# A change to a kernel

A Trainium2 kernel in raw Bass. Each change is traced through the code before it is run; then its result is given, and at the end why.

## The inputs

From the reference program:

~~~python
kernel_name = 'mk_hybrid_d1_jaxref_r8_5ee010'
~~~

The reference program's inputs, by name, type and shape:

~~~text
L0_attn_a_tokens: float32 [8, 256, 128]
L0_attn_a_Wq: float32 [128, 256]
L0_attn_a_Wkv: float32 [128, 1280]
L0_attn_a_Wout: float32 [1024, 128]
L0_attn_b_W: float32 [32, 128]
L0_attn_b_b: float32 [32]
L0_ffn_gate_w: float32 [32, 128]
L0_ffn_expert_gate: float32 [32, 64, 128]
L0_ffn_expert_up: float32 [32, 64, 128]
L0_ffn_expert_down: float32 [32, 128, 64]
L0_ffn_shared_gate_w: float32 [64, 128]
L0_ffn_shared_up_w: float32 [64, 128]
L0_ffn_shared_down_w: float32 [128, 64]
~~~

## The kernel

This version passes the check below. Parts that the changes do not touch are left out, as marked.

~~~python
from contextlib import ExitStack
import numpy as np
import concourse.bass as bass
from concourse import mybir
F32 = mybir.dt.float32
F32R = mybir.dt.float32r
I32 = mybir.dt.int32
ALU = mybir.AluOpType
ACT = mybir.ActivationFunctionType
AX = mybir.AxisListType
P = 128
B, L, D = 8, 256, 128
T = B * L
NT = T // P
H, DK, DV = 16, 16, 64
SLOT = 32
HG = P // SLOT
NG = H // HG
NS = B * NG
E, I, TOPK, NGRP, TOPG = 32, 64, 8, 8, 4
# ... lines 21 to 32 left out
NORM_EPS = 1e-12
BW = P + K
NQ = NG // 2 + 1
WQ_G, WK_G = (0, 1, 4, 5), (2, 3)
W_V = 2 * NQ * P
WA = W_V + H * DV
FIRST_WEIGHTS = (("in_wv0", slice(W_V, W_V + 512)), ("in_wv1", slice(W_V + 512, WA)), ("in_wq0", slice(0, 4 * P)),
                 ("in_wq1", slice(4 * P, W_V)))
# ... lines 41 to 51 left out
class Sems:
    def __init__(self, ctx, nc, names):
        self.by_name = {n: ctx.enter_context(nc.semaphore(n)) for n in names.split()}
    def __call__(self, name):
        return self.by_name[name]
class Turns:
# ... lines 58 to 60 left out
    def add(self, bank, *job):
        self.count[bank] += 1
        self.at[job] = (bank, self.count[bank])
def attention_turns(turns):
    order = [("xT", 0)]
    def coming(n, *names):
# ... lines 67 to 74 stand in the diff
        order += coming(n, ("g", n, 0), ("g", n, 2), ("g", n, 1)) + [("nb", n)]
        order += coming(n, ("v", n, 0, 0), ("v", n, 0, 1)) + [("nt", n)] + ([("px", 0)] if b == B - 2 else [])
        order += coming(n, ("v", n, 1, 0), ("v", n, 1, 1)) + late(r, ("y", r, 0))
        if b == B - 1:
            order += [("pc", 0), ("y", r, 1), ("ft", q), ("F", q, 0), ("F", q, 1)]
            break
        order += coming(n + 1, ("xT", n + 1)) + late(q, ("ft", q)) + late(r, ("y", r, 1))
        order += ([("pl", 0)] if b == B - 2 else []) + late(q, ("F", q, 0), ("F", q, 1))
    for k, job in enumerate(order):
        turns.add((W0, W1, W2)[k % 3], *job)
    r, q = B - 2, B - 1
    for bank, job in ((W0, ("F", r, 2)), (W1, ("F", r, 3)), (W2, ("nb", B + 1)), (W0, ("y", r, 0)), (W1, ("nt", B + 1)),
                      (W0, ("y", r, 1)), (W1, ("ft", q))):
        turns.add(bank, *job)
    for k, job in enumerate([("F", q, g) for g in range(NG)] + [("y", q, 0), ("y", q, 1)]):
        turns.add((W0, W1)[k % 2], *job)
def expert_turns(turns):
    for u in range(NU + 1):
        if u + 1 < NU:
            turns.add(MB, "px", u + 1)
            turns.add(MB, "pl", u + 1)
            if u == 0:
                turns.add(MB, "pt", u + 1)
        if u:
            turns.add(MB, "fo", u - 1)
        if 2 <= u < NC + 2:
            turns.add(W1, "mx", u - 2)
            turns.add(W1, "ml", u - 2)
        if u and u + 1 < NU:
            turns.add(W1, "pt", u + 1)
        if 2 <= u < NC + 2:
            turns.add(W1, "mb", u - 2)
            turns.add(MB, "mu", u - 2)
            turns.add(W1, "mo", u - 2)
        if u == NU:
            turns.add(W1, "fo_b", NU - 1)
        if u + 1 < NU:
            turns.add(MB, "pc", u + 1)
# ... lines 113 to 117 left out
    at, last = {}, {}
# ... lines 119 to 128 left out
def hybrid_layer(nc, x_in, wa_in, wo_in, wb_in, bb_in, gw_in, wf_in, sd_in, band, wdram, out):
# ... lines 130 to 133 left out
    with ExitStack() as ctx:
        def sb(name, shape, dt=F32):
            return ctx.enter_context(nc.sbuf_tensor(name, shape, dt))
        X = sb("X", [P, NT * D])
        ident = sb("ident", [P, P])
# ... lines 139 to 145 stand in the diff
        rowg = sb("rowg", [P, 1])
        sel = sb("sel", [P, 2, P], F32R)
        Fpad = sb("Fpad", [P, 2, P])
        wout = sb("wout", [P, H * DV // P, D])
        wfh = sb("wfh", [P, WF + P], F32R)
# ... lines 151 to 156 left out
        stats = sb("stats", [P, CT, 6])
        mv = sb("mv", [P, CT, 2])
        ve = sb("ve", [P, CT])
        rstd = sb("rstd", [P, CT])
# ... lines 161 to 180 left out
        wfs = sb("wfs", [P, STAGES, PC])
        lT = sb("lT", [P, P])
        wTs = sb("wTs", [P, P])
        unread = sb("unread", [P, 1])
        PS = ctx.enter_context(nc.psum_tensor("PS", [P, 8, 512], F32))
# ... lines 186 to 192 stand in the diff
        M = Sems(ctx, nc, "m_stats m_mv m_ve m_nm m_rstd m_sh m_xn m_mx m_ls m_e m_es m_er m_w m_put m_get m_bs2")
        fin_out = ctx.enter_context(nc.semaphore("out_written"))
        def full(*job):
            bank, k = turns.at[job]
            return Z(f"full{bank}"), k
        def freed(*job):
            bank, k = turns.at[job]
            return Z(f"free{bank}"), k
# ... lines 201 to 204 left out
        with ExitStack() as att:
            def ab(name, shape, dt=F32):
                return att.enter_context(nc.sbuf_tensor(name, shape, dt))
            wah = ab("wah", [P, WA], F32R)
            wal = ab("wal", [P, WA], F32R)
            xTh = ab("xTh", [P, L], F32R)
            xTl = ab("xTl", [P, L], F32R)
            sqv = ab("sqv", [P, H * DV])
            qs = ab("qs", [P, 2, L])
            sqq = ab("sqq", [P, 2, L])
            sqk = ab("sqk", [P, 2 * L])
            v = ab("v", [P, 2, 2, H * DV])
            qk = ab("qk", [P, 2, NQ, 2 * L])
            rl = ab("rl", [P, 2, 2, 2 * L])
            aT = ab("aT", [P, 2, HG, 2 * L])
            Osb = ab("Osb", [P, 2, NG, 2 * L])
            sqO = ab("sqO", [P, NG, 2 * L])
            OTs = ab("OTs", [P, NG, 2 * L])
            n2T = ab("n2T", [P, L])
            n2 = ab("n2", [P, 2, 2, H, 2])
            nv = ab("nv", [P, 2, 2, H])
            nm = ab("nm", [P, 2, 2 * H])
            rr = ab("rr", [P, 3, 2, 2 * H])
            vi = ab("vi", [P, 2, H])
            vc = ab("vc", [P, 2, H])
            n2o = ab("n2o", [P, 2, H])
            sr = ab("sr", [P, 2, H])
            nn = ab("nn", [P, 2, H, 2])
            nmx = ab("nmx", [P, 2, H])
            rec = ab("rec", [P, 2, H])
            f1 = ab("f1", [P, 2, H])
            th = ab("th", [P, 2, H])
            ff = ab("ff", [P, 2, H])
            FT = ab("FT", [P, L], F32R)
            xnA = ab("xnA", [P, 2, P])
            stA = ab("stA", [P, 2, 6])
# ... lines 241 to 246 stand in the diff
                return rest.enter_context(nc.sbuf_tensor(name, shape, dt))
            wbc0 = rb("wbc0", [P, NE, CH])
            sil = rb("sil", [P, 2, CH])
            hb = rb("hb", [P, RING, CH])
            hh = rb("hh", [P, RING, CH], F32R)
# ... lines 252 to 276 left out
        block = ctx.enter_context(nc.Block())
# ... lines 278 to 303 left out
        def _(sp):
# ... lines 305 to 325 left out
            def spread_weights(u):
                sp.wait_ge(*freed("pc", u))
# ... lines 328 to 333 left out
                if u == 0:
                    sp.wait_ge(*full("v", B - 1, 1, 1))
                    sp.wait_ge(A("n2v"), 2 * B)
                if u == 1:
                    sp.wait_ge(*freed("y", B - 1, 1))
# ... lines 339 to 346 left out
            def store(c):
                sp.wait_ge(*freed("fo", NC + c))
# ... lines 349 to 356 left out
            sp.wait_ge(*freed("fo", NU - 1))
# ... lines 358 to 361 left out
        def _(pool):
# ... lines 363 to 371 left out
            def inverse_deviation(r):
                pool.wait_ge(A("mv"), 2 * (r + 1))
                after(pool, A("xn"), 2 * r)
                g.tensor_scalar(veA[:, :], mvA[:, :, 1], LN_EPS, None, ALU.add).then_inc(A("ve"), 1)
                pool.wait_ge(A("ve"), r + 1)
                g.tensor_tensor(rsA[:, :], veA[:, :], half[:, 1:2].to_broadcast([P, 2]), ALU.pow).then_inc(A("rstd"), 1)
            g.memset(zero[:, :], 0.0).then_inc(cs("zero"), 1)
            g.memset(gs[:, :, NGRP:], -9.0).then_inc(cs("sel1"), 1)
# ... lines 380 to 386 stand in the diff
            def value_scales(n, t):
                pool.wait_ge(A("nv"), 2 * n + t + 1)
                after(pool, A("vp"), 2 * n)
                g.tensor_tensor(vi[:, t, :], nv[:, n % 2, t, :], half[:, 1:2].to_broadcast([P, H]),
                                ALU.pow).then_inc(A("vi"), 1)
                pool.wait_ge(A("vi"), 2 * n + t + 1)
# ... lines 393 to 403 stand in the diff
                vt = v[:, n % 2, t, :].rearrange("p (h d) -> p h d", d=DV)
                g.tensor_tensor(vt, vt, vc[:, t, :].unsqueeze(2).to_broadcast([P, H, DV]), ALU.mult).then_inc(A("vp"), 1)
            def output_norms(q):
                pool.wait_ge(*gathered(q))
                g.tensor_tensor(sr[:, :, :], n2o[:, :, :], half[:, 0:1].unsqueeze(2).to_broadcast([P, 2, H]),
# ... lines 409 to 414 stand in the diff
                pool.wait_ge(*gathered(q))
                signal = A("sr") if it else A("sr_half")
                g.tensor_tensor(sr[:, it, :], n2o[:, it, :], half[:, 0:1].to_broadcast([P, H]), ALU.pow).then_inc(signal, 1)
            def last_output_scales():
                q = B - 1
# ... lines 420 to 422 left out
                g.tensor_tensor(by_groups(nn[:, :, :, 0]), by_groups(sr[:, :, :]), query_norms(q), ALU.mult).then_inc(A("n"), 1)
            def prep_deviation(u):
                pool.wait_ge(F("p_mv"), CT * (u + 1))
                after(pool, F("p_xn"), CT * u)
                g.tensor_scalar(ve[:, :], mv[:, :, 1], LN_EPS, None, ALU.add).then_inc(F("p_ve"), 1)
                g.tensor_scalar(nmean[:, :], mv[:, :, 0], -1.0, None, ALU.mult).then_inc(F("p_nm"), 1)
                pool.wait_ge(F("p_ve"), u + 1)
                g.tensor_tensor(rstd[:, :], ve[:, :], half[:, 1:2].to_broadcast([P, CT]), ALU.pow).then_inc(F("p_rstd"), 1)
                pool.wait_ge(F("p_nm"), u + 1)
                pool.wait_ge(F("p_rstd"), u + 1)
                g.tensor_tensor(shift[:, :], nmean[:, :], rstd[:, :], ALU.mult).then_inc(F("p_sh"), 1)
            def prep_low(u):
                pool.wait_ge(*freed("px", u))
                g.tensor_tensor(fxl[u % 2][:, :], x32[:, :], fxh[u % 2][:, :].bitcast(F32), ALU.subtract).then_inc(F("p_xl"), 1)
            def first_powers(t):
                pool.wait_ge(A("nv"), t + 1)
                g.tensor_tensor(vi[:, t, :], nv[:, 0, t, :], half[:, 1:2].to_broadcast([P, H]),
                                ALU.pow).then_inc(A("vi"), 1)
            for k, (name, cols) in enumerate(FIRST_WEIGHTS[2:]):
                pool.wait_ge(ld(name), 16)
# ... lines 443 to 449 stand in the diff
            pool.wait_ge(A("vi"), 2)
            g.tensor_tensor(by_group(vc, 1), by_group(vi, 1), key_norms(0, 1), ALU.mult).then_inc(A("vc"), 2)
            scale_values(0, 1)
# ... lines 453 to 470 stand in the diff
            def mix_deviation(c):
                pool.wait_ge(M("m_mv"), CT * (c + 1))
                after(pool, M("m_xn"), CT * c)
                g.tensor_scalar(mve[:, :], mmv[:, :, 1], LN_EPS, None, ALU.add).then_inc(M("m_ve"), 1)
                g.tensor_scalar(mnmean[:, :], mmv[:, :, 0], -1.0, None, ALU.mult).then_inc(M("m_nm"), 1)
# ... lines 476 to 479 left out
                g.tensor_tensor(mshift[:, :], mnmean[:, :], mrstd[:, :], ALU.mult).then_inc(M("m_sh"), 1)
# ... lines 481 to 486 left out
            for u in range(NU):
                for p in range(NE if u < NU - 1 else NE - 1):
# ... lines 489 to 499 left out
                    if p == 14 and u + 2 < NU:
                        prep_deviation(u + 2)
        @block.scalar
        def _(act):
# ... lines 504 to 512 left out
            def tokens_high(n):
                act.wait_ge(*full("xT", n))
                if n:
                    act.wait_ge(*full("g", n - 1, NQ - 1))
                s.activation(xTh[:, :], PS[:, bank_of("xT", n), 0:L], ACT.Copy).then_inc(A("xTh"), 1)
            def keep_values(n, t, k):
                act.wait_ge(*full("v", n, t, k))
                after(act, A("av"), NG * (n - 1))
                s.activation(v[:, n % 2, t, k * 512:(k + 1) * 512], PS[:, bank_of("v", n, t, k), :],
                             ACT.Copy).then_inc(free_of("v", n, t, k), 1)
            def square_values(n, t):
                act.wait_ge(*freed("v", n, t, 0))
                act.wait_ge(*freed("v", n, t, 1))
                after(act, A("n2v"), 2 * n + t)
                s.activation(sqv[:, :], v[:, n % 2, t, :], ACT.Square).then_inc(A("sqv"), 1)
# ... lines 528 to 533 stand in the diff
                act.wait_ge(*full("nb", n - 1))
                s.activation(sqk[:, :], qk[:, n % 2, 1, :], ACT.Square).then_inc(A("sqk"), 1)
            def relu_half(i, f):
                act.wait_ge(A("S"), 2 * i + f + 1)
                after(act, A("a"), 2 * (i - 1) + f + 1)
                s.activation(rl[:, f, :, :], PS[:, S0 + 2 * f:S0 + 2 * f + 2, :], ACT.Relu).then_inc(A("relu"), 1)
            def relu(i):
# ... lines 541 to 543 left out
            def keep_output(i):
                b, g = divmod(i, NG)
                act.wait_ge(A("av"), i + 1)
                if b >= 2:
                    act.wait_ge(*freed("F", b - 2, g))
                s.activation(Osb[:, b % 2, g, :], PS[:, O0, :], ACT.Copy).then_inc(A("Oc"), 1)
                if b >= 1:
                    act.wait_ge(*outputs_summed(b - 1))
                s.activation(sqO[:, g, :], PS[:, O0, :], ACT.Square).then_inc(A("sqO"), 1)
            def keep_norms(n):
                act.wait_ge(*full("nb", n))
                if n:
                    act.wait_ge(*full("nt", n - 1))
                s.activation(n2T[:, :], PS[:, bank_of("nb", n), 0:L], ACT.Copy).then_inc(free_of("nb", n), 1)
            def keep_factors(q):
# ... lines 559 to 561 left out
                s.activation(FT[:, :], PS[:, bank_of("ft", q), 0:L], ACT.Copy).then_inc(free_of("ft", q), 1)
# ... lines 563 to 568 left out
            def prep_normalise(u, tiles=range(CT)):
# ... lines 570 to 572 left out
                for t in tiles:
                    s.activation(xnp[:, t, :], Xt((u % NC) * CT + t), ACT.Identity, bias=shift[:, t:t + 1],
                                 scale=rstd[:, t:t + 1]).then_inc(F("p_xn"), 1)
# ... lines 576 to 587 left out
            def prep_scores(u):
                act.wait_ge(*full("pt", u))
                s.activation(th0[:, :], PS[:, bank_of("pt", u), 0:P], ACT.Tanh, scale=0.5).then_inc(free_of("pt", u), 1)
                act.wait_ge(*freed("pt", u))
# ... lines 592 to 594 left out
                act.wait_ge(*full("pc", u))
                after(act, F("wput"), 16 * CT * u)
                s.activation(wTs[:, :], PS[:, bank_of("pc", u), 0:P], ACT.Copy).then_inc(free_of("pc", u), 1)
            tokens_high(0)
            keep_values(0, 0, 0)
            keep_values(0, 0, 1)
# ... lines 601 to 613 stand in the diff
                relu_half(NG * b + 1, 0)
                if more:
                    keep_group(n, 0)
                relu_half(NG * b + 1, 1)
                if last:
                    prep_scores(0)
                if more:
                    keep_group(n, 2)
                    keep_group(n, 1)
                    square_keys(n)
                keep_output(NG * b)
                if last:
                    keep_norms(n)
# ... lines 627 to 629 left out
                if more:
                    keep_norms(n)
# ... lines 632 to 643 left out
                relu(NG * b + 3)
# ... lines 645 to 773 left out
            act.wait_ge(*freed("fo_b", NU - 1))
# ... lines 775 to 777 left out
        def _(dve):
            v_ = nc.vector
            dve.wait_ge(cs("rid"), 1)
            v_.tensor_scalar(rowm[:, :], rowid[:, :], HG - 1, None, ALU.bitwise_and).then_inc(cs("rm"), 1)
# ... lines 782 to 784 left out
            v_.tensor_scalar(rowh[:, :], rowid[:, :], P - DK, None, ALU.bitwise_and).then_inc(cs("rh"), 1)
            dve.wait_ge(cs("rh"), 1)
            v_.tensor_copy(rowg[:, :], rowh[:, :]).then_inc(cs("rg"), 1)
            for m in range(HG):
                v_.tensor_scalar(sel[:, m // 2, (m % 2) * DV:(m % 2 + 1) * DV], rowf[:, 0:1].to_broadcast([P, DV]), float(m), None,
                                 ALU.is_equal).then_inc(cs("sel"), 1)
            def token_stats(r):
                if r == 1:
                    dve.wait_ge(ld("in_x1"), 16)
                if r == 2:
                    dve.wait_ge(ld("in_x"), 16)
                for t in range(2):
                    v_.bn_stats(stA[:, t, :], Xt(2 * r + t)).then_inc(A("stats"), 1)
                after(dve, A("rstd"), r)
                dve.wait_ge(A("stats"), 2 * (r + 1))
                for t in range(2):
                    v_.bn_aggr(mvA[:, t, :], stA[:, t, :]).then_inc(A("mv"), 1)
            def normalise(r):
                dve.wait_ge(A("rstd"), r + 1)
                if r:
                    dve.wait_ge(*full("xT", r - 1))
                for t in range(2):
                    v_.tensor_scalar(xnA[:, t, :], Xt(2 * r + t), mvA[:, t, 0:1], rsA[:, t:t + 1],
                                     ALU.subtract, ALU.mult).then_inc(A("xn"), 1)
            def tokens_low(n):
                dve.wait_ge(A("xTh"), n + 1)
                v_.tensor_tensor(xTl[:, :], PS[:, bank_of("xT", n), 0:L], xTh[:, :].bitcast(F32),
                                 ALU.subtract).then_inc(free_of("xT", n), 1)
# ... lines 813 to 823 stand in the diff
                    dve.wait_ge(cs("floors"), 2)
                v_.tensor_reduce(n2[:, n % 2, t, :, 0], sqv[:, :].rearrange("p (h d) -> p h d", d=DV),
# ... lines 826 to 846 stand in the diff
                for f in range(2):
                    dve.wait_ge(A("relu"), 2 * i + f + 1)
                    after(dve, A("av"), i - 1)
                    v_.scalar_tensor_tensor(aT[:, i % 2, 2 * f:2 * f + 2, :], PS[:, S0 + 2 * f:S0 + 2 * f + 2, :], 0.0,
                                            rl[:, f, :, :], ALU.max, ALU.mult).then_inc(A("a"), 1)
            def gather_norms(q):
                n = q + 2
                dve.wait_ge(*full("nt", n))
                after(dve, A("sr"), q)
                n2i = PS[:, bank_of("nt", n), 0:2 * P].rearrange("p (i c x) -> p i c x", i=2, c=NG)
                done = A("n2o") if n < B else free_of("nt", n)
                v_.tensor_copy(by_groups(n2o[:, :, :]), n2i[:, :, :, 0:HG]).then_inc(done, 1)
            def output_factors(q):
# ... lines 860 to 862 left out
                v_.reciprocal(rec[:, :, :], nmx[:, :, :]).then_inc(A("rec"), 1)
                dve.wait_ge(A("rec"), q + 1)
                v_.tensor_tensor(by_groups(f1[:, :, :]), by_groups(rec[:, :, :]), query_norms(q), ALU.mult).then_inc(A("f1"), 1)
                dve.wait_ge(A("f1"), q + 1)
                dve.wait_ge(A("th"), q + 1)
                v_.tensor_tensor(ff[:, :, :], f1[:, :, :], th[:, :, :], ALU.mult).then_inc(A("ff"), 1)
# ... lines 869 to 873 left out
                high, low = slots[:, :, :, 0:HG], slots[:, :, :, HG:2 * HG]
# ... lines 875 to 877 left out
            def scale_output(q, g):
# ... lines 879 to 881 left out
                dve.wait_ge(A("Oc"), NG * q + g + 1)
                v_.tensor_tensor(OTs[:, g, :], Osb[:, q % 2, g, :], PS[:, bank_of("F", q, g), :],
                                 ALU.mult).then_inc(free_of("F", q, g), 1)
            def add_attention(q, it):
                dve.wait_ge(*full("y", q, it))
                v_.tensor_tensor(Xt(2 * q + it), Xt(2 * q + it), PS[:, bank_of("y", q, it), 0:P], ALU.add).then_inc(
# ... lines 888 to 892 left out
            def prep_stats(u):
                if u < NC:
                    dve.wait_ge(*freed("y", 2 * u + 1, 1))
                else:
                    dve.wait_ge(*freed("mo", u - NC))
                for t in range(CT):
                    v_.bn_stats(stats[:, t, :], Xt((u % NC) * CT + t)).then_inc(F("p_stats"), 1)
                after(dve, F("p_sh"), u)
                dve.wait_ge(F("p_stats"), CT * (u + 1))
                for t in range(CT):
                    v_.bn_aggr(mv[:, t, :], stats[:, t, :]).then_inc(F("p_mv"), 1)
            def group_scores(u):
                dve.wait_ge(F("p_sc"), u + 1)
                v_.tensor_reduce(gs[:, :, 0:NGRP], sc[:, :].rearrange("p (t g e) -> p t g e", t=CT, e=EPG), AX.X,
                                 ALU.add).then_inc(F("p_gs"), 1)
# ... lines 908 to 916 left out
            def mask_scores(u):
# ... lines 918 to 921 left out
                v_.tensor_tensor(ms[:, :, :].rearrange("p t (g e) -> p (t g) e", e=EPG),
                                 sc[:, :].rearrange("p (g e) -> p g e", e=EPG),
                                 gsel[:, :].unsqueeze(2).to_broadcast([P, CT * NGRP, EPG]), ALU.mult).then_inc(F("p_ms"), 1)
# ... lines 925 to 927 left out
            def choose_experts(u):
# ... lines 929 to 931 left out
                v_.tensor_reduce(ws[:, :], m8[:, :, :], AX.X, ALU.add).then_inc(F("p_ws"), 1)
            def combine(u):
# ... lines 934 to 936 left out
                v_.reciprocal(winv[:, :], ws[:, :]).then_inc(F("p_winv"), 1)
# ... lines 938 to 941 left out
                v_.scalar_tensor_tensor(comb[:, :, :], winv[:, :].unsqueeze(2).to_broadcast([P, CT, E]), 1e12, wsel[:, :, :],
                                        ALU.min, ALU.mult).then_inc(F("p_comb"), 1)
            dve.wait_ge(cs("ind0"), 1)
            for s in range(2):
                for par in range(2):
                    v_.memset(ind[par * DV:(par + 1) * DV, s, 2 * s + par:2 * s + par + 1], 1.0).then_inc(cs("ind"), 1)
            v_.memset(wfl[I:P, WSD:WSD + P].bitcast(F32), 0.0).then_inc(cs("sdz"), 1)
            dve.wait_ge(ld("in_x0"), 16)
            token_stats(0)
            normalise(0)
# ... lines 952 to 955 left out
            def first_scale_values():
                dve.wait_ge(A("vi"), 1)
                dve.wait_ge(A("rr"), 1)
                v_.tensor_tensor(by_group(vc, 0), by_group(vi, 0), key_norms(0, 0), ALU.mult).then_inc(A("vc0"), 1)
                dve.wait_ge(A("vc0"), 1)
                dve.wait_ge(A("sqv"), 1)
                vt = v[:, 0, 0, :].rearrange("p (h d) -> p h d", d=DV)
                v_.tensor_tensor(vt, vt, vc[:, 0, :].unsqueeze(2).to_broadcast([P, H, DV]), ALU.mult).then_inc(A("vp"), 1)
# ... lines 964 to 979 stand in the diff
            dve.wait_ge(cs("fpad"), 1)
            for b in range(B):
                n, q, r = b + 1, b - 1, b - 2
                more, last = n < B, b == B - 1
                if r >= 0:
                    scale_output(r, 2)
                    scale_output(r, 3)
                if n + 1 < B:
                    token_stats(n + 1)
# ... lines 989 to 996 stand in the diff
                    mask_scores(0)
# ... lines 998 to 1003 stand in the diff
                if last:
                    choose_experts(0)
                    combine(0)
                    add_attention(r, 0)
                elif b:
                    gather_norms(q)
                if more:
                    pair_norms(n)
# ... lines 1012 to 1040 left out
            def hidden(u, p):
                n = pair(u, p)
                dve.wait_ge(F("silu"), n + 1)
                if p < NE:
                    bank = up_bank[u, p][0]
                    dve.wait_ge(F("U"), u * NE + p + 1)
                    v_.tensor_tensor(PS[:, bank, :], sil[:, n % 2, :], PS[:, bank, :], ALU.mult).then_inc(F("t"), 1)
# ... lines 1048 to 1051 left out
                    v_.tensor_tensor(hb[:, n % RING, :], PS[:, bank, :], wbc[u % 2][:, p, :], ALU.mult).then_inc(F("h"), 1)
                else:
                    after(dve, *low_of(n - RING))
                    v_.tensor_tensor(hb[0:I, n % RING, :], sil[0:I, n % 2, :], PS[I:P, G0 + n % 2, :],
                                     ALU.mult).then_inc(F("h"), 1)
# ... lines 1057 to 1060 left out
            def add_experts(u):
                c = u % NC
                dve.wait_ge(*full("fo", u))
                v_.tensor_tensor(Xt(c * CT, CT), Xt(c * CT, CT), PS[:, bank_of("fo", u), :], ALU.add).then_inc(
                    free_of("fo", u), 1)
            def mix_stats(c):
                dve.wait_ge(*freed("fo", c))
# ... lines 1068 to 1073 left out
            def mix_logits(c):
                dve.wait_ge(*full("ml", c))
                v_.tensor_tensor(lb[:, :, :], PS[:, bank_of("ml", c), 0:CT * K].rearrange("p (t k) -> p t k", t=CT),
                                 bb[:, :].unsqueeze(1).to_broadcast([P, CT, K]), ALU.add).then_inc(free_of("ml", c), 1)
                dve.wait_ge(*freed("ml", c))
# ... lines 1079 to 1083 left out
            def mix_weights(c):
                dve.wait_ge(M("m_e"), c + 1)
                v_.tensor_reduce(es[:, :], ee[:, :, :], AX.X, ALU.add).then_inc(M("m_es"), 1)
                dve.wait_ge(M("m_es"), c + 1)
                v_.reciprocal(er[:, :], es[:, :]).then_inc(M("m_er"), 1)
                dve.wait_ge(M("m_er"), c + 1)
                after(dve, M("m_put"), 16 * CT * (c - 1))
                v_.tensor_tensor(wS[:, c % 2, :, :], ee[:, :, :], er[:, :].unsqueeze(2).to_broadcast([P, CT, K]),
                                 ALU.mult).then_inc(M("m_w"), 1)
# ... lines 1093 to 1098 left out
            def add_mix(c):
                dve.wait_ge(*full("mo", c))
                v_.tensor_tensor(Xt(c * CT, CT), Xt(c * CT, CT), PS[:, bank_of("mo", c), :], ALU.add).then_inc(
# ... lines 1102 to 1160 left out
            v_.tensor_tensor(Xt(NT - CT, h), Xt(NT - CT, h), PS[:, bank_of("fo", NU - 1), 0:h * P], ALU.add).then_inc(
                free_of("fo", NU - 1), 1)
            dve.wait_ge(*full("fo_b", NU - 1))
            v_.tensor_tensor(Xt(NT - h, h), Xt(NT - h, h), PS[:, bank_of("fo_b", NU - 1), 0:h * P], ALU.add).then_inc(
                free_of("fo_b", NU - 1), 1)
        @block.tensor
        def _(pe):
            def mm(o, w, m, start, stop):
                return nc.tensor.matmul(o, w, m, start=start, stop=stop)
# ... lines 1170 to 1180 left out
            def transpose_tokens(n):
                pe.wait_ge(A("xn"), 2 * (n + 1))
# ... lines 1183 to 1192 left out
            def group(n, j):
                bank, done = turn("g", n, j)
                for part in range(2):
                    cols = slice((2 * j + part) * P, (2 * j + part + 1) * P)
                    last = split3(PS[:, bank, part * L:(part + 1) * L], wah[:, cols], wal[:, cols],
                                  xTh[:, :], xTl[:, :])
                last.then_inc(done, 1)
            def score(i):
                if i >= NS:
                    return
                b, g = divmod(i, NG)
                jq, q0, k0 = WQ_G[g] // 2, WQ_G[g] % 2 * L, g // 2 * L
                pe.wait_ge(*freed("g", b, jq))
                pe.wait_ge(*freed("g", b, 1))
                after(pe, A("a"), 2 * i)
                for jt in range(2):
                    for s in range(HG):
                        rows = slice(SLOT * s, SLOT * (s + 1))
                        last = mm(PS[:, S0 + s, jt * L:(jt + 1) * L], qk[rows, b % 2, 1, k0 + jt * P:k0 + (jt + 1) * P],
                                  qk[rows, b % 2, jq, q0:q0 + L], True, True)
                        if jt == 1 and s % 2 == 1:
                            last.then_inc(A("S"), 1)
            def score_half(i, f):
                b, g = divmod(i, NG)
                jq, q0, k0 = WQ_G[g] // 2, WQ_G[g] % 2 * L, g // 2 * L
                after(pe, A("a"), 2 * (i - 1) + f + 1)
                for jt in range(2):
                    for s in (2 * f, 2 * f + 1):
                        rows = slice(SLOT * s, SLOT * (s + 1))
                        last = mm(PS[:, S0 + s, jt * L:(jt + 1) * L], qk[rows, b % 2, 1, k0 + jt * P:k0 + (jt + 1) * P],
                                  qk[rows, b % 2, jq, q0:q0 + L], True, True)
                last.then_inc(A("S"), 1)
            def attend(i):
                b, g = divmod(i, NG)
                pe.wait_ge(A("vp"), 2 * (b + 1))
                after(pe, A("sqO"), i)
                for s in range(2):
                    pe.wait_ge(A("a"), 2 * i + s + 1)
                    for jt in range(2):
                        for par in range(2):
                            h = HG * g + 2 * s + par
                            last = mm(PS[par * DV:(par + 1) * DV, O0, s * L:(s + 1) * L],
                                      v[:, b % 2, jt, h * DV:(h + 1) * DV],
                                      aT[:, i % 2, 2 * s + par, jt * L:(jt + 1) * L], jt == 0, jt == 1)
                last.then_inc(A("av"), 1)
            def output_sums(n):
                pe.wait_ge(A("sqO"), NG * (n - 1))
                bank, done = turn("nb", n)
                for s in range(2):
                    for g in range(NG):
                        last = mm(PS[SLOT * g:SLOT * (g + 1), bank, 0:L], ind[:, s, :], sqO[:, g, s * L:(s + 1) * L],
                                  s == 0, s == 1 and n >= B)
                last.then_inc(A("nbo") if n < B else done, 1)
            def pair_sums(n):
                if n < 2:
# ... lines 1248 to 1259 stand in the diff
                bank, done = turn("nt", n)
                for it in range(2):
                    last = nc.tensor.transpose(PS[:, bank, it * P:(it + 1) * P], n2T[:, it * P:(it + 1) * P], ident[:, :])
                last.then_inc(done, 1)
            def transpose_factors(q):
# ... lines 1265 to 1269 left out
            def spread_factors(q, pair_of_groups):
                pe.wait_ge(*freed("ft", q))
                groups = (2 * pair_of_groups, 2 * pair_of_groups + 1)
                turns_of = [turn("F", q, g) for g in groups]
                for s in range(2):
                    for g, (bank, done) in zip(groups, turns_of):
                        rows = slice(SLOT * g, SLOT * (g + 1))
                        last = mm(PS[:, bank, s * L:(s + 1) * L], sel[rows, s, :], FT[rows, :], True, True)
                        if s == 1:
                            last.then_inc(done, 1)
            def project(q, it):
                for g in range(NG):
                    pe.wait_ge(*freed("F", q, g))
                bank, done = turn("y", q, it)
                nk = H * DV // P
                for k in range(nk):
                    last = mm(PS[:, bank, 0:P], OTs[:, k // 2, (k % 2) * L + it * P:(k % 2) * L + (it + 1) * P], wout[:, k, :],
# ... lines 1287 to 1294 left out
            def prep_logits(u):
                pe.wait_ge(F("p_x32"), u + 1)
                bank, done = turn("pl", u)
                for t in range(CT):
                    last = mm(PS[t * E:(t + 1) * E, bank, 0:P], gw[:, :], x32[:, t * P:(t + 1) * P], True, True)
                last.then_inc(done, 1)
            def prep_turn_logits(u):
                pe.wait_ge(*freed("pl", u))
# ... lines 1303 to 1308 left out
            def keep_busy(times):
                for _ in range(times):
                    nc.tensor.transpose(PS[:, O0, 0:P], ident[:, :], ident[:, :])
            def fill_idle(times, *job):
                bank, k = turns.at[job]
                after(pe, Z(f"free{bank}"), k - 1)
                for _ in range(times):
                    nc.tensor.transpose(PS[:, bank, 0:P], ident[:, :], ident[:, :])
            pe.wait_ge(cs("id"), 1)
            keep_busy(20)
            transpose_tokens(0)
            keep_busy(4)
            pe.wait_ge(*freed("xT", 0))
            pe.wait_ge(cs("wal"), 2)
            for t in range(2):
# ... lines 1324 to 1338 stand in the diff
            pe.wait_ge(ld("in_gw"), 16)
# ... lines 1340 to 1347 stand in the diff
                elif b != 2:
                    score(NG * b + 1)
                if r >= 0:
                    spread_factors(r, 1)
                if last_batch:
                    prep_turn_logits(0)
                if more:
                    pe.wait_ge(*freed("xT", n))
                    for j in (0, 2, 1):
                        group(n, j)
# ... lines 1358 to 1360 left out
                score(NG * b + 2)
                if more:
                    pair_sums(n)
# ... lines 1364 to 1371 left out
                score(NG * b + 3)
# ... lines 1373 to 1381 left out
                score(NG * b + 4)
# ... lines 1383 to 1399 left out
            def gate_up(u, p):
# ... lines 1401 to 1416 left out
                if u == 0 and p == 1:
                    pe.wait_ge(A("sqO"), NS)
# ... lines 1419 to 1423 left out
            def down(u, p):
# ... lines 1425 to 1435 left out
                else:
                    cols = slice(WSD, WSD + P)
                    mm(PS[:, D0, :], wfh[:, cols], hhs[:, :], False, False)
                    mm(PS[:, D0, :], wfl[:, cols], hhs[:, :], False, True).then_inc(F("dn"), 1)
# ... lines 1440 to 1451 left out
            def mix_logits(c):
                pe.wait_ge(*freed("mx", c))
# ... lines 1454 to 1468 left out
            def mix_apply(c):
                pe.wait_ge(*freed("mb", c))
                pe.wait_ge(*freed("mu", c))
# ... lines 1472 to 1544 left out
def layout(L0_attn_a_tokens, L0_attn_a_Wq, L0_attn_a_Wkv, L0_attn_a_Wout, L0_attn_b_W, L0_attn_b_b, L0_ffn_gate_w,
# ... lines 1546 to 1553 left out
    for g in range(NG):
        heads = slice(HG * g, HG * (g + 1))
# ... lines 1556 to 1586 left out
~~~

## The check

Each version is built for the chip and then run in the instruction-level simulator with its race detector on. The run must end, and the outputs must be finite and agree with the reference within bounds. A version can fail by a data race, a semaphore race, a deadlock, NaN or inf, wrong values, a read of memory that it has not written, or a refusal by the build. The simulator fills memory that was never written with NaN and refuses most reads of bytes that still belong to an earlier tile.

## Change 1, to the kernel above

~~~diff
--- before.py
+++ after.py
@@ -67,8 +67,8 @@
         return list(names) if n < B else []
     def late(q, *names):
         return list(names) if q >= 0 else []
-    order += [("v", 0, t, k) for t in range(2) for k in range(2)] + [("g", 0, j) for j in range(NQ)]
-    order += [("xT", 1), ("nb", 0), ("nt", 0)]
+    order += [("v", 0, t, k) for t in range(2) for k in range(2)] + [("g", 0, 1), ("g", 0, 0)]
+    order += [("nb", 0), ("nt", 0), ("g", 0, 2), ("xT", 1)]
     for b in range(B):
         n, q, r = b + 1, b - 1, b - 2
         order += late(r, ("F", r, 2), ("F", r, 3)) + ([("pt", 0)] if b == B - 1 else [])
@@ -139,7 +139,7 @@
         half = sb("half", [P, 2])
         rowid = sb("rowid", [P, 1], I32)
         ind = sb("ind", [P, 2, SLOT])
-        indp = sb("indp", [P, SLOT])
+        indp = sb("indp", [P, 2, SLOT])
         rowm = sb("rowm", [P, 1], I32)
         rowf = sb("rowf", [P, 1])
         rowh = sb("rowh", [P, 1], I32)
@@ -186,7 +186,7 @@
         Z = Sems(ctx, nc, "full0 full5 full6 full7 free0 free5 free6 free7")
         ld = Sems(ctx, nc, "in_x0 in_x in_wv0 in_wv1 in_wq0 in_wq1 in_x1 in_wo in_wf0 in_wf1 in_wf2 in_wf3 in_wf4 in_wf5 in_wf6 in_wf7 in_sd in_gw in_wb in_bb zeroed")
         cs = Sems(ctx, nc, "id0 id half floors rid ind0 indp0 ind indp rm rf rh rg sel fpad zero sel1 sdz wah wal wph wpl wfh wfl sdh sdl")
-        A = Sems(ctx, nc, "stats mv ve rstd xn xTh vraw sqv n2v nv n2o nbo qs sqq sqk rr vi vc0 vc vp S relu a av Oc sqO "
+        A = Sems(ctx, nc, "stats mv ve rstd xn xTh vraw sqv n2v nv n2o nbo qs sqq sqk nq0 rq0 rr vi vc0 vc vp S relu a av Oc sqO "
                           "sr sr_half n th nmx rec f1 ff fhi f")
         F = Sems(ctx, nc, "p_stats p_mv p_ve p_nm p_rstd p_sh p_xn p_x32 p_xl p_th p_sc p_gs p_g8 p_gr p_gm p_gsel p_ms p_m8 p_mr "
                           "p_ws p_wsel p_winv p_comb wput bc0 bc1 bc2 bc3 bc4 bc5 G U silu t h hh hl hl_last hls dn oT oT_b")
@@ -241,6 +241,8 @@
             mvA = ab("mvA", [P, 2, 2])
             veA = ab("veA", [P, 2])
             rsA = ab("rsA", [P, 2])
+            sq0 = ab("sq0", [P, 2, L])
+            nq0 = ab("nq0", [P, 2, H])
         wa = Osb[:, :, :, :].rearrange("p a g l -> p (a g l)")[:, 0:WA]
         with ExitStack() as rest:
             def rb(name, shape, dt=F32):
@@ -380,7 +382,7 @@
             g.memset(gr[:, :, TOPG:], -9.0).then_inc(cs("sel1"), 1)
             g.memset(Fpad[:, :, :], 0.0).then_inc(cs("fpad"), 1)
             g.memset(ind[:, :, :], 0.0).then_inc(cs("ind0"), 1)
-            g.memset(indp[:, :], 0.0).then_inc(cs("indp0"), 1)
+            g.memset(indp[:, :, :], 0.0).then_inc(cs("indp0"), 1)
             g.memset(n2[:, :, :, :, :], NORM_EPS * NORM_EPS).then_inc(cs("floors"), 1)
             g.memset(nn[:, :, :, :], NORM_EPS).then_inc(cs("floors"), 1)
             inverse_deviation(0)
@@ -393,11 +395,14 @@
                 pool.wait_ge(A("rr"), n + 1)
                 g.tensor_tensor(by_group(vc, t), by_group(vi, t), key_norms(n, t), ALU.mult).then_inc(A("vc"), 1)
             def square_queries(n, k):
+                made = (2, 0)[n] + k if n < 2 else 2 * n + k
+                squared = sqq if n else sq0
                 pool.wait_ge(*freed("g", n, 2 * k))
-                pool.wait_ge(*full("nb", n - 1))
+                if n:
+                    pool.wait_ge(*full("nb", n - 1))
                 g.tensor_tensor(qs[:, k, :], qk[:, n % 2, 2 * k, 0:L], qk[:, n % 2, 2 * k, L:2 * L], ALU.add).then_inc(A("qs"), 1)
-                pool.wait_ge(A("qs"), 2 * n + k + 1)
-                g.tensor_tensor(sqq[:, k, :], qs[:, k, :], qs[:, k, :], ALU.mult).then_inc(A("sqq"), 1)
+                pool.wait_ge(A("qs"), made + 1)
+                g.tensor_tensor(squared[:, k, :], qs[:, k, :], qs[:, k, :], ALU.mult).then_inc(A("sqq"), 1)
             def scale_values(n, t):
                 pool.wait_ge(A("vc"), 2 * n + t + 1)
                 pool.wait_ge(A("sqv"), 2 * n + t + 1)
@@ -409,6 +414,8 @@
                                 ALU.pow).then_inc(A("sr"), 1)
                 pool.wait_ge(A("sr"), q + 1)
                 after(pool, A("f"), q)
+                if q == 0:
+                    pool.wait_ge(A("rq0"), 1)
                 g.tensor_tensor(by_groups(nn[:, :, :, 0]), by_groups(sr[:, :, :]), query_norms(q), ALU.mult).then_inc(A("n"), 1)
             def last_output_norms(it):
                 q = B - 1
@@ -443,7 +450,8 @@
                 g.tensor_copy(wah[:, cols], wa[:, cols]).then_inc(cs("wph"), 1)
                 pool.wait_ge(cs("wph"), k + 1)
                 g.tensor_tensor(wal[:, cols], wa[:, cols], wah[:, cols].bitcast(F32), ALU.subtract).then_inc(cs("wpl"), 1)
-            inverse_deviation(1)
+                if k == 0:
+                    inverse_deviation(1)
             first_powers(0)
             first_powers(1)
             pool.wait_ge(A("rr"), 1)
@@ -453,18 +461,20 @@
             for b in range(B):
                 if b + 1 < B:
                     square_queries(b + 1, 0)
+                    square_queries(b + 1, 1)
                 if b + 2 < B:
                     inverse_deviation(b + 2)
-                if b + 1 < B:
-                    square_queries(b + 1, 1)
+                if b == 0:
+                    square_queries(0, 0)
+                    square_queries(0, 1)
+                if b == B - 3:
+                    prep_deviation(0)
                 if b:
                     output_norms(b - 1)
                 if b + 1 < B:
                     for t in range(2):
                         value_scales(b + 1, t)
                         scale_values(b + 1, t)
-                if b == B - 4:
-                    prep_deviation(0)
                 if b == B - 2:
                     prep_deviation(1)
                     prep_low(0)
@@ -528,6 +538,8 @@
             def keep_group(n, j):
                 act.wait_ge(*full("g", n, j))
                 after(act, A("S"), 2 * NG * (n - 1))
+                if n == 2 and j % 2 == 0:
+                    act.wait_ge(A("qs"), 3 + j // 2)
                 s.activation(qk[:, n % 2, j, :], PS[:, bank_of("g", n, j), :], ACT.Copy).then_inc(free_of("g", n, j), 1)
             def square_keys(n):
                 act.wait_ge(*freed("g", n, 1))
@@ -601,13 +613,13 @@
             square_values(0, 0)
             keep_values(0, 1, 0)
             keep_values(0, 1, 1)
+            keep_group(0, 1)
             keep_group(0, 0)
-            keep_group(0, 1)
             square_values(0, 1)
-            keep_group(0, 2)
+            keep_norms(0)
             relu(0)
             tokens_high(1)
-            keep_norms(0)
+            keep_group(0, 2)
             for b in range(B):
                 n, q = b + 1, b - 1
                 more, last = n < B, b == B - 1
@@ -813,11 +825,12 @@
             def mark_pair_rows():
                 dve.wait_ge(cs("indp0"), 1)
                 dve.wait_ge(cs("rg"), 1)
-                for par in range(2):
-                    for s in range(HG):
-                        c = HG * (par + 1) + s
-                        v_.tensor_scalar(indp[:, c:c + 1], rowg[:, 0:1], float(SLOT * s + DK * par), None,
-                                         ALU.is_equal).then_inc(cs("indp"), 1)
+                for late in range(2):
+                    for par in range(2):
+                        for s in range(HG):
+                            c = HG * (1 + 2 * late + par) + s
+                            v_.tensor_scalar(indp[:, late, c:c + 1], rowg[:, 0:1], float(SLOT * s + DK * par), None,
+                                             ALU.is_equal).then_inc(cs("indp"), 1)
             def value_norms(n, t):
                 dve.wait_ge(A("sqv"), 2 * n + t + 1)
                 if n == 0 and t == 0:
@@ -826,21 +839,24 @@
                                  AX.X, ALU.add).then_inc(A("n2v"), 1)
                 dve.wait_ge(A("n2v"), 2 * n + t + 1)
                 v_.tensor_reduce(nv[:, n % 2, t, :], n2[:, n % 2, t, :, :], AX.X, ALU.max).then_inc(A("nv"), 1)
-            def first_square_queries(k):
-                dve.wait_ge(*freed("g", 0, 2 * k))
-                v_.tensor_tensor(qs[:, k, :], qk[:, 0, 2 * k, 0:L], qk[:, 0, 2 * k, L:2 * L], ALU.add).then_inc(A("qs"), 1)
-                dve.wait_ge(A("qs"), k + 1)
-                v_.tensor_tensor(sqq[:, k, :], qs[:, k, :], qs[:, k, :], ALU.mult).then_inc(A("sqq"), 1)
             def first_square_keys():
                 dve.wait_ge(*freed("g", 0, 1))
                 v_.tensor_tensor(sqk[:, :], qk[:, 0, 1, :], qk[:, 0, 1, :], ALU.mult).then_inc(A("sqk"), 1)
             def pair_norms(n):
                 dve.wait_ge(*full("nt", n))
                 sums = PS[:, bank_of("nt", n), 0:2 * P].rearrange("p (i c x) -> p i c x", i=2, c=NG)
-                v_.tensor_scalar(nm[:, :, :].rearrange("p i (c x) -> p i c x", c=NG), sums[:, :, :, HG:3 * HG],
+                if n == 2:
+                    v_.tensor_scalar(nq0[:, :, :].rearrange("p i (c x) -> p i c x", c=2), sums[:, :, 0:2, 3 * HG:5 * HG],
+                                     NORM_EPS * NORM_EPS, None, ALU.max).then_inc(A("nq0"), 1)
+                c = 0 if n else 2
+                heads = slice(c * 2 * HG, 2 * H)
+                v_.tensor_scalar(nm[:, :, heads].rearrange("p i (c x) -> p i c x", x=2 * HG), sums[:, :, c:NG, HG:3 * HG],
                                  NORM_EPS * NORM_EPS, None, ALU.max).then_inc(free_of("nt", n), 1)
                 dve.wait_ge(*freed("nt", n))
-                v_.reciprocal(rr[:, n % 3, :, :], nm[:, :, :]).then_inc(A("rr"), 1)
+                v_.reciprocal(rr[:, n % 3, :, heads], nm[:, :, heads]).then_inc(A("rr"), 1)
+                if n == 2:
+                    dve.wait_ge(A("nq0"), 1)
+                    v_.reciprocal(rr[:, 0, :, 0:H], nq0[:, :, :]).then_inc(A("rq0"), 1)
             def squares(i):
                 if i >= NS:
                     return
@@ -964,16 +980,14 @@
             first_weights_low(0)
             first_weights_low(1)
             tokens_low(0)
+            token_stats(1)
             mark_pair_rows()
-            token_stats(1)
+            normalise(1)
             value_norms(0, 0)
-            first_square_queries(0)
             first_square_keys()
-            normalise(1)
             value_norms(0, 1)
-            first_square_queries(1)
+            pair_norms(0)
             squares(0)
-            pair_norms(0)
             tokens_low(1)
             first_scale_values()
             dve.wait_ge(cs("sel1"), 2)
@@ -989,8 +1003,6 @@
                 if b == B - 2:
                     prep_stats(1)
                 squares(NG * b + 1)
-                if n + 1 < B:
-                    normalise(n + 1)
                 if last:
                     group_scores(0)
                     choose_groups(0)
@@ -998,6 +1010,8 @@
                 if b and more:
                     for k in pieces_in(q, [0, 1]):
                         weight_low(k)
+                if n + 1 < B:
+                    normalise(n + 1)
                 if last:
                     gather_norms(q)
                 squares(NG * b + 2)
@@ -1248,12 +1262,16 @@
                     bank, done = turn("nb", n)
                 else:
                     bank, done = turns.at["nb", n][0], full("nb", n)[0]
-                pe.wait_ge(A("sqq"), 2 * (n + 1))
+                if n:
+                    pe.wait_ge(A("sqq"), 2 if n == 1 else 2 * (n + 1))
                 pe.wait_ge(A("sqk"), n + 1)
-                pe.wait_ge(cs("indp"), 2 * HG)
+                pe.wait_ge(cs("indp"), 4 * HG)
+                if n == 2:
+                    for c in range(2):
+                        mm(PS[SLOT * c:SLOT * (c + 1), bank, 0:L], indp[:, 1, :], sq0[:, c, :], False, False)
                 for c in range(NG):
-                    squared = sqq[:, c, :] if c < 2 else sqk[:, (c - 2) * L:(c - 1) * L]
-                    last = mm(PS[SLOT * c:SLOT * (c + 1), bank, 0:L], indp[:, :], squared, n < 2, True)
+                    squared = sqq[:, c, :] if c < 2 and n else sqk[:, c % 2 * L:(c % 2 + 1) * L]
+                    last = mm(PS[SLOT * c:SLOT * (c + 1), bank, 0:L], indp[:, 0, :], squared, n < 2, True)
                 last.then_inc(done, 1)
             def transpose_norms(n):
                 pe.wait_ge(*freed("nb", n))
@@ -1324,15 +1342,16 @@
                 values(0, t, 0)
                 values(0, t, 1)
             pe.wait_ge(cs("wpl"), 1)
+            group(0, 1)
             group(0, 0)
-            group(0, 1)
+            keep_busy(6)
+            pair_sums(0)
+            score(0)
+            transpose_norms(0)
             pe.wait_ge(cs("wpl"), 2)
             group(0, 2)
-            fill_idle(4, "xT", 1)
-            score(0)
             transpose_tokens(1)
-            pair_sums(0)
-            transpose_norms(0)
+            keep_busy(10)
             pe.wait_ge(cs("ind"), 4)
             pe.wait_ge(cs("sel"), 4)
             pe.wait_ge(ld("in_wo"), 16)
@@ -1340,8 +1359,8 @@
             for b in range(B):
                 n, q, r = b + 1, b - 1, b - 2
                 more, last_batch = n < B, b == B - 1
-                if b < 2:
-                    fill_idle(4 if b == 0 else 8, "g", n, 0)
+                if b == 1:
+                    fill_idle(8, "g", n, 0)
                 if b == 0:
                     score_half(1, 0)
                     score_half(1, 1)
~~~

### Trace

1. Hunks in order.
 - Turns: the prologue tail becomes g01, g00, nb0, nt0, g02, xT1.
 - `indp` grows to [P,2,SLOT]; its memset follows.
 - Semaphores `nq0` and `rq0` are new; buffers `sq0` [P,2,L] and `nq0` [P,2,H] are appended to the attention scope.
 - Pool: `square_queries` also serves batch 0; `output_norms(0)` waits on `rq0`; `inverse_deviation(1)`, the query squares and `prep_deviation(0)` move.
 - ACT: `keep_group` gets a `qs` wait at n=2; the prologue is reordered.
 - DVE: `mark_pair_rows` fills two planes, `first_square_queries` goes, `pair_norms` splits, the prologue and `normalise(n + 1)` move.
 - PE: `pair_sums` gets extra matmuls at n=2; the prologue is reordered and some fillers change.

2. Turns. xT0 is index 0, and the four v jobs are 1 to 4 on W1, W2, W0, W1. Then g01=5 (W2), g00=6 (W0), nb0=7 (W1), nt0=8 (W2), g02=9 (W0), xT1=10 (W1). Eleven entries as before, so later banks stay put. PE issues g01, g00, nb0, nt0, g02, xT1, the same order per bank: W0 g00 then g02, W1 nb0 then xT1, W2 g01 then nt0.

3. Does the prologue hang?
 - PE `pair_sums(0)` needs `sqk` 1 and `indp` 16.
 - DVE `first_square_keys` waits on g01 freed, which ACT does in its first `keep_group`. Before it DVE runs `normalise(1)`, needing `rstd` 2 from Pool after the first wq piece; that piece waits only on a load, and `inverse_deviation(1)` on `mv` 4 and `xn` 2, both issued earlier on DVE.
 - `value_norms(0, 0)` needs `sqv` 1, made before the groups.
 - ACT `square_values(0,1)` needs `n2v` 1, which comes earlier on DVE. `keep_norms(0)` then meets nb0.
 - PE `score(0)` needs g00 and g01 freed, and `transpose_norms(0)` needs nb0 freed.
 - DVE `pair_norms(0)` gets nt0, and `squares(0)` follows ACT `relu(0)`.
 - `group(0,2)` needs W0 free at 3 (g00). `transpose_tokens(1)` needs W1 free at 3 (nb0) and `xn` 4.
 - ACT `tokens_high(1)` waits for g02 full and xT1 full, both independent of ACT's later `keep_group(0, 2)`.
 No cycle appears.

4. Weights for the new group order: group(0,1) reads columns 256:512 and group(0,0) 0:256, both in `in_wq0` (0:512), under `wpl` 1. Group 2 reads 512:768 under `wpl` 2. Closed.

5. `keep_busy(6)` and `keep_busy(10)` write `PS[:, O0]`. The first reader of O0 is `keep_output(0)` after `av` 1, and `attend(0)` is issued later on PE. The Trainium skill's PSUM page says matmuls start and complete in program order, so attend lands after the fillers, and its `jt == 0` start overwrites them.

6. Is every row of nb0 written? At n=0, `c < 2 and n` is falsy, so c=0,1,2,3 use sqk halves 0,1,0,1. All four 32-row slots are written with start True. `n2T` and nt0 are therefore finite. `pair_norms(0)` takes c=2, heads 16:32, sums 2:4, columns 4:12: shape [P,2,2,8] on both sides. The query half of `rr[:, 0]` stays unwritten for now.

7. Who fills `rr[:, 0, :, 0:16]` before its readers? Pool `output_norms(0)` waits on `rq0` 1. DVE at b=1 does `gather_norms(0)`, then `pair_norms(2)`, which reads columns 12:20 into nq0, waits `nq0` and writes the reciprocal with `rq0`. `indp[:, 1]` marks c = 4·(3+par)+s = 12..19, which matches; plane 0 gives 4..11 as before. The printed `output_factors` part derives `f1` from `rec`, made from `nmx`; the line joining nmx to `n` is left out, though the maximum is formed from `nn` by its use.

8. Accumulation at n=2. `output_sums(2)` opens all four quadrants with s == 0. The extra matmuls use start False on slots 0 and 1 with 32 output columns, so the bits are already set, and the ordinary pair sums follow with start False. Rows 0..3, 4..11 and 12..19 are separate, the other rows adding zeros. The values are sound, at the skill's quadrant-wise `has_written` rule.

9. Counts of `qs` and `sqq`. Pool order: (1,0) made 0, (1,1) made 1, (0,0) made 2, (0,1) made 3, (2,0) made 4, (2,1) made 5, then 6 and 7. PE waits 2 at n=1, 6 at n=2, 8 at n=3, and 16 at n=7. `sq0` is complete at sqq 4, below 6. DVE no longer increments either semaphore, so there is one producer.

10. Overwrites. `keep_group(2,0)` waits `qs` 3, the add of (0,0); `keep_group(2,2)` waits `qs` 4. These guard qk slot 0. Those adds come in Pool's b=0 trip after `inverse_deviation(2)`, which needs `mv` 6 from DVE's `token_stats(2)` early in b=0, so no cycle with ACT at b=1. `qs[:, 0]` is rewritten by (0,0) after the (1,0) product reads it: same Pool queue, same partitions per core, and the `ve` 3 wait sits between, on an instruction issued after that product. The skill's cross-core warning concerns reading another core's partitions, which does not occur. `sqq` for n=2 waits full nb1.

11. `normalise(n + 1)` now follows `weight_low`. Pool's `inverse_deviation(b + 2)` additionally follows the freeing of g(b+1,2): ACT reaches that after `relu_half(4b+1, 1)`, and DVE has issued `squares(4b)` and goes on to `squares(4b+1)` before normalise. PE groups need xT(n), normalised a trip earlier. No ring. The waits of `weight_low` are left out.

12. `prep_deviation(0)` moves to b=5, after `square_queries(6, *)`. DVE `prep_stats(1)` at b=6 needs `p_sh` 1, available. On ACT, px(0) is a job of b=6; the exact line of `prep_normalise(0)` is left out. In the printed ACT loop the group copies stand ahead of the unprinted parts, so a call inside b=5 there would be met.

13. `nt` reads: at n=2 the nq0 read precedes the nm read that frees the bank, both on DVE in FIFO order. `rr` slot 0 is next written by `pair_norms(3)`, which needs sqq 8, made by Pool after `output_norms(0)`. The tensors grow by 2048+128+128 bytes; the total cannot be formed from the print.

14. Forecast: the riskiest new access is the late write of `rr[:, 0, :, 0:H]` with its batch-0 squares; `pool.wait_ge(A("rq0"), 1)` and the `qs` wait in `keep_group` close it. Remaining doubt lies in unprinted waits around the moved `normalise` and `prep_deviation(0)`. No printed line leads to a failure, so a pass is expected.

Verdict before the run: it passes the check (chance of passing: 77 in 100).

### Result

The version passed the check. It also gave the right result on a Trainium2 chip.

## Why change 1 passed

A near version failed with a data race:

~~~text
RaceCondition: Single-core race (core 0)
WRITE(qk) without proper synchronization with prior op READ(qk) which is Pool instruction #37, but this WRITE is only synchronized with Pool instructions through #36.
Prior Instruction I-399 :  PL TensorTensor wait:S[free6]>=3 out=[dt.float32@qs_set:[[512, 128], [1, 256]]] in=[dt.float32@qk_set:[[3072, 128], [1, 256]], dt.float32@qk_set+256:[[3072, 128], [1, 256]]] op=AluOpType.add  update:S[qs]++1
Current Instruction I-1272 : ACT Activation wait:S[S]>=8 out=[dt.float32@qk_set:[[3072, 128], [1, 512]]] in=[dt.float32@PS_set+3072:[[4096, 128], [1, 512]], 0, 1, 0] func=ActivationFunctionType.Copy  update:S[free6]++1
~~~

From that version to this one:

~~~diff
--- before.py
+++ after.py
@@ -539,4 +539,6 @@
                 act.wait_ge(*full("g", n, j))
                 after(act, A("S"), 2 * NG * (n - 1))
+                if n == 2 and j % 2 == 0:
+                    act.wait_ge(A("qs"), 3 + j // 2)
                 s.activation(qk[:, n % 2, j, :], PS[:, bank_of("g", n, j), :], ACT.Copy).then_inc(free_of("g", n, j), 1)
             def square_keys(n):
~~~

Change 1 moves the batch-0 query squares from DVE in the prologue to Pool, after those of batch 1. They now read `qk` slot 0 late. `keep_group(2, j)` writes the same slot, since `n % 2` is 0. Its `after(act, A("S"), 2 * NG * (n - 1))`, printed as `S[S]>=8`, covers the score reads on PE but not Pool's reads.

Before the change, `pair_sums(0)` waited for `sqq` 2, which followed both batch-0 squares.

The near version lacks only the `qs` wait. Its message pairs Pool #37, the add of columns 0 and 256 into `qs` column 0, which is `square_queries(0, 0)`, with I-1272, ACT's 512-column copy into `qk` column 0, which is `keep_group(2, 0)`. ACT was ordered with Pool only through #36, likely the last power of `inverse_deviation(2)`, which reaches ACT through `normalise(2)` and the groups.

Only Pool raises `qs`, in the order (1,0), (1,1), (0,0), (0,1). So `act.wait_ge(A("qs"), 3 + j // 2)` asks 3 for j=0 and 4 for j=2, each the add that reads that slice. The rule, from the message, is that an overwrite needs a wait reaching the last read of each other engine that reads the bytes. The j=2 pair was not reported (not run).

The trace in hindsight. The forecast was right. Step 10 decided it: it tied `qs` 3 and 4 to the adds of (0,0) and (0,1) and saw that they guard `qk` slot 0. Step 9's counts, on which it rests, recount correctly.

Two details are false. Step 3 says the first wq piece "waits only on a load"; between its copy and its subtract it also waits `cs("wph")` 1, raised by Pool's own copy, so no cycle follows. Step 8 gives the extra matmuls "32 output columns"; each writes `PS[SLOT * c:SLOT * (c + 1), bank, 0:L]`, which is 32 rows by 256 columns, and its conclusion stands because `output_sums(2)` covers the same region.

Step 12 rested on the unprinted place of `prep_normalise(0)`, and step 11 on the unprinted waits of `weight_low`. Step 7 rested on the unprinted line from `nn` to `nmx`. The pass settles in the simulator that these raise no hang, race or wrong value; the chip result was also right.

To carry over. When reads of a double-buffered slot move to another engine or later in the program, check that the slot's next writer waits, directly or through other engines, on a count that is reached only after the last moved read of the bytes it overwrites.
